# A change to a kernel

A Trainium2 kernel in raw Bass. Each change is traced through the code before it is run; then its result is given, and at the end why.

## The inputs

From the reference program:

~~~python
kernel_name = 'mk_gnn_resnorm_d1_gnn_r8_82d4e1'
~~~

The reference program's inputs, by name, type and shape:

~~~text
x: float32 [12500, 128]
src: int32 [200000]
dst: int32 [200000]
edge_attr_42: float32 [200000, 42]
edge_weight: float32 [200000]
node_vec: float32 [12500]
L0_gnn_w_rel1: float32 [10, 128, 128]
L0_gnn_root1: float32 [128, 128]
L0_gnn_b1: float32 [128]
L0_gnn_w_rel2: float32 [10, 128, 128]
L0_gnn_root2: float32 [128, 128]
L0_gnn_b2: float32 [128]
~~~

## The kernel

This version passes the check below. Parts that the changes do not touch are left out, as marked.

~~~python
import concourse.bass as bass
from concourse import mybir
from contextlib import ExitStack
F32 = mybir.dt.float32
BF16 = mybir.dt.bfloat16
I32 = mybir.dt.int32
U32 = mybir.dt.uint32
ALU = mybir.AluOpType
ACT = mybir.ActivationFunctionType
AX = mybir.AxisListType
N = 12500
E = 200000
C = 128
R = 10
MSG = 42
TYPE0 = 16
P = 128
GT = 8
# ... lines 19 to 29 left out
NBLOCK = -(-N // P)
# ... lines 31 to 38 left out
LASTE = E - (NGROUP - 1) * GE
LASTP = LASTE // GT
TE = U * GE
XR = 4
# ... lines 43 to 45 left out
def general_path(nc, ctx, branch_sems, x, src, dst, edge_attr, w_rel1, root1, b1, w_rel2, root2, b2, out, table1, table2,
# ... lines 47 to 49 left out
    with mem:
        def sb(name, shape, dt=F32):
            return mem.enter_context(nc.sbuf_tensor("g_" + name, shape, dt))
        def sem(name):
            shared = next(free, None)
            return ctx.enter_context(nc.semaphore("g_" + name)) if shared is None else shared
        ident = sb("ident", [P, P])
# ... lines 57 to 90 left out
        x_in = sb("x_in", [P, XR, C])
        h_s = sb("h_s", [P, 2, P])
        y_out = sb("y_out", [P, 2, RC])
        rows = sb("rows", [P, U, GT, C])
        wall = [rows[:, 0:2, :, :].rearrange("p s j c -> p (s j) c")[:, 0:R, :], sb("wall1", [P, R, C])]
        idx_s = sb("idx_s", [P, U, GT], U32)
        hit = sb("hit", [P, U, GT, W], BF16)
        hit_typ = sb("hit_typ", [P, U, GT, R], BF16)
# ... lines 99 to 107 left out
        S = room[:, 0:2 * GT * W].rearrange("p (q j w) -> p q j w", q=2, j=GT)
# ... lines 109 to 114 left out
        ps_agg = mem.enter_context(nc.psum_tensor("g_ps_agg", [P, 512], F32))
        ps_cnt = mem.enter_context(nc.psum_tensor("g_ps_cnt", [P, 512], F32))
        ps_y = [mem.enter_context(nc.psum_tensor(f"g_ps_y{k}", [P, 512], F32)) for k in range(3)]
# ... lines 118 to 129 left out
        attr_used = sem("attr_used")
# ... lines 131 to 139 left out
        x_loaded = [sem(f"x_loaded{r}") for r in range(XR)]
        xt_ready = sem("xt_ready")
        xt_done = sem("xt_done")
        y_ready = sem("y_ready")
        y_taken = sem("y_taken")
# ... lines 145 to 148 left out
        idx_ready = sem("idx_ready")
# ... lines 150 to 154 left out
        hit_ready = sem("hit_ready")
        cnt_ready = sem("cnt_ready")
        cnt_done = sem("cnt_done")
        S_ready = sem("S_ready")
        agg_ready = sem("agg_ready")
        agg_done = sem("agg_done")
        own = sem("own")
        held = sem("held")
# ... lines 163 to 185 left out
        def load_attr(eng, i, last=False, done=None):
# ... lines 187 to 276 left out
            def load_x(b, r):
                n = LASTN if isinstance(b, int) and b == NBLOCK - 1 else P
                sp.dma_start(x_in[0:n, r, :], x[bass.ds(b * P, n), :]).then_inc(x_loaded[r], 16)
# ... lines 280 to 365 left out
            def take_xt(b, q, n, used):
                act.wait_ge(xt_ready, b + 1)
                if used is not None:
                    act.wait_ge(root_ready, used)
                a_.copy(h_s[:, q, 0:n], ps_xt[q][:, 0:n]).then_inc(xt_done, 1)
# ... lines 371 to 407 left out
            def next_indices(l, i, s):
                act.wait_ge(agg_ready, i * U + (l * NGROUP + s + 1))
                if l == 0 and s == 0:
                    act.wait_ge(typed, i + 2)
                give_indices(i * U + (U + s), s)
            def relu(u, last=False):
                n = P + LASTN if last else 2 * P
                a_.activation(h_s[:, :, :].rearrange("p q n -> p (q n)")[:, 0:n], acc[:, bass.ds(u * (2 * P), n)],
                              ACT.Relu).then_inc(relu_done, 1)
# ... lines 417 to 445 left out
            def root_of_variance(u):
                act.wait_ge(fin_z, u + 2)
                a_.activation(std[:, :], mv[:, :, 1], ACT.Sqrt, bias=eps[:, 0:1]).then_inc(fin_std, 1)
# ... lines 449 to 474 left out
            def turn_x(w, r, n=P, first=False):
                w, r = w + r // XR, r % XR
                q = r % 2
                pe.wait_ge(x_loaded[r], w * 16 + 16)
                if not first:
                    pe.wait_ge(xt_done, w * XR + (r - 1))
                t_.transpose(ps_xt[q][:, 0:n], x_in[0:n, r, :], ident[0:n, 0:n]).then_inc(xt_ready, 1)
# ... lines 482 to 513 left out
            def count(slot):
                for j in range(GT):
                    last = t_.matmul(counts, lhsT=hit_typ[:, slot, j, :], rhs=hit[:, slot, j, :],
                                     start=(j == 0), stop=(j == GT - 1))
                return last
# ... lines 519 to 619 left out
        def general_dve(dve):
            v_ = nc.vector
            steps = [0]
            def link(ins):
                steps[0] += 1
                ins.then_inc(own, 1)
                dve.wait_ge(own, steps[0])
# ... lines 627 to 665 left out
            G_ = NGROUP
# ... lines 667 to 691 left out
            def bc1(ap, n, w):
                return ap.rearrange("p (u w) -> p u w", u=1).to_broadcast([P, n, w])
# ... lines 694 to 752 left out
            def add_counts(g):
                win = count_window(row_count, g)
                dve.wait_ge(cnt_ready, g + 1)
                dve.wait_ge(cnt_done, g + 1)
                v_.tensor_tensor(win, counts, win, ALU.add).then_inc(cnt_done, 1)
# ... lines 758 to 763 left out
            def make_S(i, s):
                return v_.tensor_tensor(S[:, s % 2, :, :], hit[:, s, :, :], bc(tiles(c_t, i * U + s), GT, W),
                                        ALU.mult)
            def add_sums(l, i, s):
                g = i * U + s
                base = dve.value_load(row_base[0:1, bass.ds(g, 1)], min_val=0, max_val=N - 1)
                dve.wait_ge(agg_ready, g + (l * NGROUP + 1))
                dve.wait_ge(agg_done, g + (l * NGROUP + 1))
                win = acc[:, bass.ds(base, W)]
                v_.tensor_tensor(win, sums, win, ALU.add).then_inc(agg_done, 1)
# ... lines 774 to 917 left out
PER = 7
LAPS = NBLOCK // PER
OCTS = 2 * NBLOCK
QUADS = 2 * OCTS
TPAD = 8 * OCTS
# ... lines 923 to 930 stand in the diff
HALFT = E - FULLT * P
NATF = (CHUNKS - 1) * P
OFFMAX = QWIN - TWIN
TOPMAX = RN - QWIN - 3 * P
# ... lines 935 to 939 left out
def gnn_kernel(nc, x, src, dst, edge_attr, w_rel1, root1, b1, w_rel2, root2, b2, out, table1, table2,
               type_row, row_scratch):
    ctx = ExitStack()
    with ctx:
        def sb(name, shape, dt=F32):
            return ctx.enter_context(nc.sbuf_tensor(name, shape, dt))
        def ps(name):
            return ctx.enter_context(nc.psum_tensor(name, [P, 512], F32))
        def sem(name):
            return ctx.enter_context(nc.semaphore(name))
# ... lines 950 to 955 left out
        turned = sem("turned")
# ... lines 957 to 963 left out
        held = sem("held")
# ... lines 965 to 967 left out
        attr_used = sem("attr_used")
        typ_step = sem("typ_step")
        typ_ready = sem("typ_ready")
        typ_turned = sem("typ_turned")
        typ_taken = sem("typ_taken")
# ... lines 973 to 981 stand in the diff
        fold_read = sem("fold_read")
        fold_done = sem("fold_done")
        x_loaded = [sem(f"x_loaded{k}") for k in range(PER)]
        xt_ready = sem("xt_ready")
        xt_taken = sem("xt_taken")
        rc_turned = sem("rc_turned")
        rc_step = sem("rc_step")
        rc_done = sem("rc_done")
        y_ready = sem("y_ready")
        y_taken = sem("y_taken")
# ... lines 992 to 998 left out
        fin_std = sem("fin_std")
# ... lines 1000 to 1007 stand in the diff
            nc, ctx, branch_sems, x, src, dst, edge_attr, w_rel1, root1, b1, w_rel2, root2, b2, out, table1, table2,
            type_row, row_scratch)
        ident = sb("ident", [P, P])
        iota_c = sb("iota_c", [P, TCOL])
# ... lines 1012 to 1016 left out
# ... lines 1017 to 1024 stand in the diff
        nat_d = sb("nat_d", [P, CHUNKS, P])
        nat_r = sb("nat_r", [P, CHUNKS, P])
        idx_t = sb("idx_t", [P, TPAD], U32)
# ... lines 1028 to 1036 stand in the diff
        flag_i = sb("flag_i", [1, 1], I32)
        sorted_p = sb("sorted_p", [P, 1])
# ... lines 1039 to 1041 left out
        typ_p = sb("typ_p", [P, 2 * GT])
# ... lines 1043 to 1055 stand in the diff
        x_in = sb("x_in", [P, PER, C])
        xt_s = sb("xt_s", [P, P])
        prod = sb("prod", [P, R + 4, C])
        z_s = sb("z_s", [P, C])
        h_s = sb("h_s", [P, C])
        o_s = sb("o_s", [P, C])
        stats = sb("stats", [P, 6])
        mv = sb("mv", [P, 2])
# ... lines 1064 to 1073 stand in the diff
        def laps(eng, singly=1):
            for start, end in [(0, 1), (1, LAPS - singly), *((n, n + 1) for n in range(LAPS - singly, LAPS))]:
                if end - start == 1:
                    yield start, start == 0, end == LAPS
# ... lines 1078 to 1088 left out
        def bc1(ap, n, w):
            return ap.rearrange("p (u w) -> p u w", u=1).to_broadcast([P, n, w])
# ... lines 1091 to 1137 left out
        def _(sp):
# ... lines 1139 to 1157 left out
            def load_x(l, b, k):
                n = block_rows(b)
                ap = (x, htab)[l]
                sp.dma_start(x_in[0:n, k, :], ap[bass.ds(b * P, n), :]).then_inc(x_loaded[k], 16)
# ... lines 1162 to 1169 left out
            for k in range(PER):
                load_x(0, k, k)
            sp.wait_ge(flags_done, 1)
            fast = sp.value_load(flag_i[0:1, 0:1], min_val=0, max_val=1)
            with sp.If(fast < 1):
# ... lines 1175 to 1180 stand in the diff
                    sp.dma_start(htab[bass.ds(b * P, n), :], h_s[0:n, :]).then_inc(h_saved, 16)
                for i, first, last in laps(sp, singly=2):
                    for k in range(PER):
                        s = i * PER + k
                        if not last:
                            sp.wait_ge(attr_used, s + 1)
# ... lines 1187 to 1198 stand in the diff
                for k in range(PER):
                    load_x(1, k, k)
                def load_resid(b):
                    n = block_rows(b)
                    sp.wait_ge(red_done, b + NBLOCK)
                    sp.dma_start(prod[0:n, R + 2, :], x[bass.ds(b * P, n), :]).then_inc(resid_in, 16)
                def save_out(b):
                    n = block_rows(b)
                    sp.wait_ge(fin_out, b + 1)
                    sp.dma_start(out[bass.ds(b * P, n), :], o_s[0:n, :]).then_inc(out_saved, 16)
# ... lines 1209 to 1221 stand in the diff
                sp.wait_ge(out_saved, 16 * NBLOCK)
        @blk.scalar
        def _(act):
            a_ = nc.scalar
# ... lines 1226 to 1247 left out
            with act.If(fast > 0):
                def give_indices(col, slot):
                    a_.copy(idx_s[:, slot, :], idx_t[:, bass.ds(col * GT, GT)]).then_inc(idx_ready, 1)
                def next_indices(l, i, o, last):
                    g = i * (2 * PER) + o
                    if last and o >= PER:
                        if l == 0:
                            act.wait_ge(agg_ready, g * 2 + 2)
                            give_indices(o - PER, o % PER)
                    else:
                        act.wait_ge(agg_ready, g * 2 + (l * QUADS + 2))
# ... lines 1259 to 1269 stand in the diff
                        act.wait_ge(h_saved, b * 16)
                    a_.activation(h_s[:, :], z_s[:, :], ACT.Relu).then_inc(relu_done, 1)
                def root_of_variance(b):
                    act.wait_ge(fin_z, b + 1)
                    a_.activation(std[:, :], mv[:, 1:2], ACT.Sqrt, bias=eps[:, 0:1]).then_inc(fin_std, 1)
                def take_block(l, b, at):
                    bb = b + l * NBLOCK
                    act.wait_ge(rc_done, bb + 1)
                    if not (l == 0 and isinstance(b, int) and b == 0):
                        act.wait_ge(red_done, bb)
                    for q in range(3):
                        act.wait_ge(y_ready, bb * 3 + (q + 1))
                        for c in range(min(4, R - 4 * q)):
                            r = 4 * q + c
# ... lines 1284 to 1318 stand in the diff
            pe.wait_ge(consts_done, NCONST)
            for n, nat in enumerate((nat_s, nat_r)):
                pe.wait_ge(nat_ready, n + 1)
                for q, bank in enumerate(tp_bank):
                    if n:
                        pe.wait_ge(turn_taken, q + 1)
                    for c in range(min(4, CHUNKS - 4 * q)):
                        ins = t_.transpose(bank[:, c * P:(c + 1) * P], nat[:, 4 * q + c, :], ident[:, :])
# ... lines 1327 to 1335 left out
            with pe.If(fast > 0):
                def turn_types(s):
                    pe.wait_ge(typ_ready, s + 1)
                    for h in range(2):
                        ins = t_.matmul(ps_misc[:, h * GT:(h + 1) * GT], lhsT=typ_a[:, h, :], rhs=pick[:, :],
                                        start=True, stop=True)
                    ins.then_inc(typ_turned, 1)
                def offsets(g):
                    _, off = nc.values_load_multi_w_load_instructions(
# ... lines 1345 to 1438 stand in the diff
            steps = [0]
            def link(ins):
                steps[0] += 1
                ins.then_inc(own, 1)
                dve.wait_ge(own, steps[0])
            v_.memset(nat_s[:, CHUNKS - 1, :].bitcast(I32), 0).then_inc(pad_set, 1)
# ... lines 1445 to 1451 left out
            for q, bank in enumerate(tp_bank):
                n = min(4 * P, TPAD - 4 * P * q)
                dve.wait_ge(turned, q + 1)
                ins = v_.tensor_copy(idx_t[:, 4 * P * q:4 * P * q + n], bank[:, 0:n])
                ins.then_inc(turn_taken, 1)
            dve.wait_ge(turn_taken, 4)
            dve.sem_inc(idx_done, 1)
            dve.wait_ge(dst_in, 48)
# ... lines 1460 to 1470 stand in the diff
                dve.wait_ge(turned, 4 + q + 1)
                v_.tensor_copy(rel_t[:, 4 * P * q:4 * P * q + n], bank[:, 0:n]).then_inc(turn_taken, 1)
            dve.wait_ge(turn_taken, 8)
            link(v_.memset(rel_t[:, TILES:TPAD], PADDST))
# ... lines 1475 to 1517 left out
            link(v_.tensor_copy(fourth[:, :], ident[:, 0:R]))
            for c in range(1, 4):
                link(v_.tensor_tensor(fourth[:, :], fourth[:, :], ident[:, 32 * c:32 * c + R], ALU.add))
            link(v_.tensor_tensor(p16[:, 8:16], p16[:, 8:16], p16[:, 0:8], ALU.mult))
# ... lines 1522 to 1528 stand in the diff
                                   *((s, 16) for s in attr_in + x_loaded), *((s, 16 * GT) for s in rows_in)):
                    dve.wait_ge(done, full)
# ... lines 1531 to 1539 stand in the diff
                    dve.wait_ge(attr_in[k], full)
                    a = attr[:, k, :, TYPE0:TYPE0 + R]
                    v_.tensor_reduce(out=amax[:, :], in_=a, op=ALU.max, axis=AX.X).then_inc(typ_step, 1)
                    dve.wait_ge(typ_step, s * 3 + 1)
                    v_.tensor_tensor(ahit[:, :, :], a, bc(amax[:, :], 2 * GT, R), ALU.is_equal).then_inc(attr_used, 1)
                    dve.wait_ge(attr_used, s + 1)
# ... lines 1546 to 1552 left out
                    for h in range(2):
                        t8 = typ_p[:, h * GT:(h + 1) * GT].rearrange("p (u j) -> p u j", u=1).to_broadcast([P, 16, GT])
                        ins = v_.scalar_tensor_tensor(out=typ_a[:, h, :].rearrange("p (a j) -> p a j", j=GT), in0=t8,
                                                      scalar=-float(R), in1=spread[:, :, :], op0=ALU.add, op1=ALU.mult)
                    ins.then_inc(typ_ready, 1)
                def take_types(s):
                    cols = bass.ds(s * (2 * GT), 2 * GT)
                    dve.wait_ge(typ_turned, s + 1)
                    v_.tensor_copy(typ_t[:, cols], ps_misc[:, 0:2 * GT])
                    v_.scalar_tensor_tensor(out=comb_t[:, cols], in0=rel_t[:, cols], scalar=float(R),
                                            in1=ps_misc[:, 0:2 * GT], op0=ALU.mult, op1=ALU.add
                                            ).then_inc(typ_taken, 1)
                def make_hits(g, sl):
                    cols = bass.ds(g * GT, GT)
                    v_.tensor_tensor(hit[:, sl, :, :], bc1(iota_w, GT, TWIN), bc(rel_t[:, cols], GT, TWIN),
                                     ALU.is_equal)
# ... lines 1569 to 1578 stand in the diff
                        pos_i[0:1, bass.ds(g * 2, 2)], engines=(DVE_,), min_val=0, max_val=RN - 1,
                        skip_runtime_bounds_check_because=IN_RANGE)
                    return pos
                def tile_places(g):
                    _, off = nc.values_load_multi_w_load_instructions(
# ... lines 1584 to 1608 stand in the diff
                    over, begin = ring[:, :, RN:RING], ring[:, :, 0:QWIN]
                    v_.tensor_tensor(cnt_ring[:, 0:QWIN], cnt_ring[:, 0:QWIN], cnt_ring[:, RN:RING], ALU.add)
                    v_.tensor_tensor(begin, begin, over, ALU.add).then_inc(fold_read, 1)
                    dve.wait_ge(fold_read, n + 1)
# ... lines 1613 to 1632 stand in the diff
                    dve.wait_ge(y_taken, bb * 3 + 6)
                    if l == 0:
                        if not (isinstance(b, int) and b == 0):
# ... lines 1636 to 1642 left out
                    v_.tensor_reduce(out=z_s[:, :], in_=prod[:, lo:hi, :].rearrange("p r o -> p o r"), op=ALU.add,
                                     axis=AX.X).then_inc(red_done, 1)
# ... lines 1645 to 1650 left out
                def normalise(b):
# ... lines 1652 to 1659 left out
                dve.wait_ge(bias_in, 32)
# ... lines 1661 to 1669 stand in the diff
                    for i, first, last in laps(dve):
# ... lines 1671 to 1715 stand in the diff
_INS = ['x', 'src', 'dst', 'edge_attr_42', 'L0_gnn_w_rel1', 'L0_gnn_root1', 'L0_gnn_b1',
# ... lines 1717 to 1736 left out
~~~

## The check

Each version is built for the chip and then run in the instruction-level simulator with its race detector on. The run must end, and the outputs must be finite and agree with the reference within bounds. A version can fail by a data race, a semaphore race, a deadlock, NaN or inf, wrong values, a read of memory that it has not written, or a refusal by the build. The simulator fills memory that was never written with NaN and refuses most reads of bytes that still belong to an earlier tile. The race detector takes semaphore waits and drains, with what follows from them, as order. Queue order serves between TensorE's matmuls and transposes, except in the row-tile case below; on another engine it does not order a compute instruction's write after an earlier compute instruction's read, whatever the distance. It also counts as data races, when nothing orders them, two engines on one PSUM bank and 32-partition quadrant, reads included; two matmuls from different row tiles of one tiling mode into one bank and quadrant; and two Pool instructions in which different Q7 cores both read or both write the same 16 partitions, the cores being counted from each operand's start partition. A wait on an engine's compute instruction covers its earlier compute instructions. Most reads of SBUF or PSUM bytes last written under another tensor's name are refused, padding included.

## Change 1, to the kernel above

~~~diff
--- before.py
+++ after.py
@@ -923,8 +923,10 @@
 CHUNKS = -(-TILES // P)
 TWIN = 14
 TCOL = TWIN * R
-QWIN = 51
+QWIN = 44
 QCOL = QWIN * R
+CCOL = QCOL
+RCOL = CCOL + 4 * TWIN
 RN = PER * P
 RING = RN + QWIN
 FULLT = E // P
@@ -973,9 +975,7 @@
         idx_ready = sem("idx_ready")
         rows_in = [sem(f"rows_in{k}") for k in range(PER)]
         hit_ready = sem("hit_ready")
-        cnt_ready = sem("cnt_ready")
-        cnt_half = sem("cnt_half")
-        cnt_taken = sem("cnt_taken")
+        cnt_step = sem("cnt_step")
         S_ready = sem("S_ready")
         agg_ready = sem("agg_ready")
         agg_taken = sem("agg_taken")
@@ -1000,8 +1000,7 @@
         fin_out = sem("fin_out")
         out_saved = sem("out_saved")
         NCONST = 10
-        branch_sems = [attr_used, typ_step, typ_ready, typ_turned, typ_taken, idx_ready, hit_ready, cnt_ready,
-                       cnt_half, cnt_taken, S_ready, agg_ready, agg_taken, fold_read, fold_done, xt_ready, xt_taken, rc_turned,
+        branch_sems = [attr_used, typ_step, typ_ready, typ_turned, typ_taken, idx_ready, hit_ready, cnt_step, S_ready, agg_ready, agg_taken, fold_read, fold_done, xt_ready, xt_taken, rc_turned,
                        rc_step, rc_done, y_ready, y_taken, ring_zeroed, red_done, relu_done, h_saved, resid_in,
                        fin_step, fin_z, fin_std, fin_out, out_saved]
         general_pool, general_sp, general_act, general_pe, general_dve = general_path(
@@ -1017,8 +1016,12 @@
         zero_b = sb("zero_b", [P, 512], BF16)
         zero_f = sb("zero_f", [P, 1])
         eps = sb("eps", [P, 1])
-        step_row = sb("step_row", [1, NBLOCK])
-        lap_row = sb("lap_row", [1, QUADS])
+        S = sb("S", [P, PER, GT, TCOL])
+        spare = S[:, :, :, :].rearrange("p a j c -> p (a j c)")
+        at = 2 * GT * TCOL
+        first_t, last_t, row_u = (spare[0:1, at + n * TPAD:at + (n + 1) * TPAD] for n in range(3))
+        lap_row = spare[0:1, at + 3 * TPAD:at + 3 * TPAD + QUADS]
+        step_row = spare[0:1, at + 3 * TPAD + QUADS:at + 3 * TPAD + QUADS + NBLOCK]
         iota_r = iota_c[:, 0:R]
         iota_w = iota_c[:, 0:TWIN]
         nat_s = sb("nat_s", [P, CHUNKS, P])
@@ -1028,9 +1031,6 @@
         rel_t = sb("rel_t", [P, TPAD])
         typ_t = sb("typ_t", [P, TPAD])
         comb_t = sb("comb_t", [P, TPAD])
-        first_t = sb("first_t", [1, TPAD])
-        last_t = sb("last_t", [1, TPAD])
-        row_u = sb("row_u", [1, TPAD])
         off_i = sb("off_i", [1, TPAD], I32)
         pos_i = sb("pos_i", [1, QUADS], I32)
         flag = sb("flag", [1, 8])
@@ -1043,13 +1043,13 @@
         typ_a = sb("typ_a", [P, 2, P], BF16)
         idx_s = sb("idx_s", [P, PER, GT], U32)
         rows = sb("rows", [P, PER, GT, C])
-        S = sb("S", [P, 2, GT, TCOL])
-        hit = sb("hit", [P, 2, GT, TWIN], BF16)
-        hit_typ = sb("hit_typ", [P, 2, GT, 32], BF16)
+        hit = sb("hit", [P, PER, GT, TWIN], BF16)
+        hit_typ = sb("hit_typ", [P, PER, GT, 32], BF16)
         ring = sb("ring", [P, R, RING])
         cnt_ring = sb("cnt_ring", [P, RING])
         fourth = sb("fourth", [P, R])
         rc_s = sb("rc_s", [P, R])
+        rc_t = sb("rc_t", [P, R])
         rc_all = sb("rc_all", [P, NBLOCK * R])
         wall = [sb(f"wall{l}", [P, R, C]) for l in range(2)]
         root = [sb(f"root{l}", [P, C]) for l in range(2)]
@@ -1064,10 +1064,8 @@
         std = sb("std", [P, 1])
         rstd = sb("rstd", [P, 1])
         PLANES = [(0, R + 2), (1, R + 4)]
-        ps_agg = [ps(f"ps_agg{q}") for q in range(2)]
+        ps_agg = [ps(f"ps_agg{q}") for q in range(4)]
         ps_y = [ps(f"ps_y{k}") for k in range(3)]
-        ps_iota = ps("ps_iota")
-        ps_cnt = ps("ps_cnt")
         ps_misc = ps("ps_misc")
         tp_bank = [*ps_y, ps_misc]
         htab = table2[0:N, :]
@@ -1175,6 +1173,11 @@
                 sp.wait_ge(clean, 1)
                 general_sp(sp)
             with sp.If(fast > 0):
+                def x_turned(l, b):
+                    if isinstance(b, int) and b == 0:
+                        sp.wait_ge(xt_ready, l + 1)
+                    else:
+                        sp.wait_ge(y_ready, b * 3 + l * (NBLOCK * 3))
                 def save_h(b):
                     n = block_rows(b)
                     sp.wait_ge(relu_done, b + 1)
@@ -1187,12 +1190,12 @@
                             if not isinstance(i, int):
                                 sp.sem_inc(held, 1)
                             load_attr(s + PER, k, last=isinstance(s, int) and s + PER == NBLOCK - 1)
-                        if not (first and k == 0):
-                            if not (last and k > 0):
-                                sp.wait_ge(xt_ready, s)
-                                load_x(0, s + (PER - 1), (k - 1) % PER)
-                        if not (first and k < 2):
-                            save_h(s - 2)
+                        if not (first and k == 0) and not (last and k > 0):
+                            x_turned(0, s - 1)
+                            load_x(0, s + (PER - 1), (k - 1) % PER)
+                        if not (first and k < 3):
+                            save_h(s - 3)
+                save_h(NBLOCK - 3)
                 save_h(NBLOCK - 2)
                 save_h(NBLOCK - 1)
                 sp.wait_ge(h_saved, 16 * NBLOCK)
@@ -1209,13 +1212,15 @@
                 for i, first, last in laps(sp):
                     for k in range(PER):
                         s = i * PER + k
-                        if not (first and k == 0):
-                            if not (last and k > 0):
-                                sp.wait_ge(xt_ready, s + NBLOCK)
-                                load_x(1, s + (PER - 1), (k - 1) % PER)
-                            load_resid(s - 1)
+                        if not (first and k == 0) and not (last and k > 0):
+                            x_turned(1, s - 1)
+                            load_x(1, s + (PER - 1), (k - 1) % PER)
                         if not (first and k < 2):
-                            save_out(s - 2)
+                            load_resid(s - 2)
+                        if not (first and k < 3):
+                            save_out(s - 3)
+                load_resid(NBLOCK - 2)
+                save_out(NBLOCK - 3)
                 load_resid(NBLOCK - 1)
                 save_out(NBLOCK - 2)
                 save_out(NBLOCK - 1)
@@ -1259,11 +1264,9 @@
                         if not isinstance(i, int):
                             act.sem_inc(held, 1)
                         give_indices(g + PER, o % PER)
-                def take_xt(l, b):
-                    act.wait_ge(xt_ready, b + (l * NBLOCK + 1))
-                    if not (l == 0 and isinstance(b, int) and b == 0):
-                        act.wait_ge(y_ready, b * 3 + l * NBLOCK * 3)
-                    a_.copy(xt_s[:, :], ps_misc[:, P:2 * P]).then_inc(xt_taken, 1)
+                def take_first_x(l):
+                    act.wait_ge(xt_ready, l + 1)
+                    a_.copy(xt_s[:, :], ps_y[2][:, 3 * C:4 * C]).then_inc(xt_taken, 1)
                 def relu(b):
                     act.wait_ge(red_done, b + 1)
                     if not (isinstance(b, int) and b == 0):
@@ -1284,35 +1287,32 @@
                             ins = a_.activation(prod[:, 2 + r, :], ps_y[q][:, c * C:(c + 1) * C], ACT.Copy,
                                                 scale=rc_s[:, r:r + 1])
                         if q == 2:
+                            if not (isinstance(b, int) and b == NBLOCK - 1):
+                                a_.copy(xt_s[:, :], ps_y[2][:, 3 * C:4 * C])
                             ins = a_.copy(prod[:, 1, :], ps_y[2][:, 2 * C:3 * C])
                         ins.then_inc(y_taken, 1)
                     a_.copy(ring[:, :, at * P:(at + 1) * P], zero_f[:, 0:1].rearrange("p (a u) -> p a u", a=1)
                             .to_broadcast([P, R, P])).then_inc(ring_zeroed, 1)
+                def finish(l, b):
+                    if l == 0:
+                        relu(b)
+                    else:
+                        root_of_variance(b)
                 for l in range(2):
+                    take_first_x(l)
                     for i, first, last in laps(act):
                         for k in range(PER):
                             s = i * PER + k
                             next_indices(l, i, 2 * k, last)
-                            if not (first and k == 0):
-                                take_xt(l, s - 1)
+                            if not (first and k < 3):
+                                finish(l, s - 3)
+                            next_indices(l, i, 2 * k + 1, last)
                             if not (first and k < 2):
-                                if l == 0:
-                                    relu(s - 2)
-                                else:
-                                    root_of_variance(s - 2)
-                            next_indices(l, i, 2 * k + 1, last)
-                            if not (first and k == 0):
-                                take_block(l, s - 1, (k - 1) % PER)
-                    take_xt(l, NBLOCK - 1)
-                    if l == 0:
-                        relu(NBLOCK - 2)
-                    else:
-                        root_of_variance(NBLOCK - 2)
-                    take_block(l, NBLOCK - 1, (NBLOCK - 1) % PER)
-                    if l == 0:
-                        relu(NBLOCK - 1)
-                    else:
-                        root_of_variance(NBLOCK - 1)
+                                take_block(l, s - 2, (k - 2) % PER)
+                    finish(l, NBLOCK - 3)
+                    for b in (NBLOCK - 2, NBLOCK - 1):
+                        take_block(l, b, b % PER)
+                        finish(l, b)
         @blk.tensor
         def _(pe):
             t_ = nc.tensor
@@ -1345,94 +1345,88 @@
                         off_i[0:1, bass.ds(g * GT, GT)], engines=(PE_,), min_val=0, max_val=OFFMAX,
                         skip_runtime_bounds_check_because=IN_RANGE)
                     return off
-                def count(g, sl):
-                    pe.wait_ge(hit_ready, g + 1)
-                    pe.wait_ge(cnt_taken, g + 1)
-                    for h in range(2):
-                        ins = t_.matmul(ps_cnt[:, h * 64:h * 64 + 4 * TWIN],
-                                        lhsT=hit_typ[:, sl, 4 * h:4 * h + 4, :].rearrange("p c r -> p (c r)"),
-                                        rhs=hit[:, sl, 4 * h:4 * h + 4, :].rearrange("p c w -> p (c w)"),
-                                        start=True, stop=True)
-                    ins.then_inc(cnt_ready, 1)
-                def aggregate(l, i, o, off, last):
+                def turn_counts(bank, at, k):
+                    return t_.matmul(bank[:, at:at + R], lhsT=cnt_ring[:, k * P:(k + 1) * P], rhs=fourth[:, :],
+                                     start=True, stop=True)
+                def count(bank, sl, h):
+                    t_.matmul(bank[:, CCOL:RCOL],
+                              lhsT=hit_typ[:, sl, 4 * h:4 * h + 4, :].rearrange("p c r -> p (c r)"),
+                              rhs=hit[:, sl, 4 * h:4 * h + 4, :].rearrange("p c w -> p (c w)"),
+                              start=True, stop=True)
+                def aggregate(l, i, o, off, last, rc=None):
                     g = i * (2 * PER) + (l * OCTS + o)
                     pe.wait_ge(S_ready, g + 1)
                     pe.wait_ge(rows_in[o % PER], rows_there(l, i, o, last))
                     for h in range(2):
+                        bank = ps_agg[o % 2 * 2 + h]
                         pe.wait_ge(agg_taken, g * 2 + (h + 1))
-                        t_.matmul(ps_agg[h][:, 0:QCOL], lhsT=zero_b[:, 0:P], rhs=zero_b[:, 0:QCOL],
+                        if l == 0:
+                            if h == 0:
+                                pe.wait_ge(hit_ready, g + 1)
+                            count(bank, o % PER, h)
+                            if h == 0 and rc is not None:
+                                pe.wait_ge(agg_taken, rc[1] + 4)
+                                turn_counts(bank, RCOL, rc[0])
+                        t_.matmul(bank[:, 0:QCOL], lhsT=zero_b[:, 0:P], rhs=zero_b[:, 0:QCOL],
                                   start=True, stop=False)
                         for c in range(4):
                             j = 4 * h + c
-                            ins = t_.matmul(ps_agg[h][:, bass.ds(off[j] * R, TCOL)], lhsT=rows[:, o % PER, j, :],
-                                            rhs=S[:, o % 2, j, :], start=False, stop=(c == 3))
+                            ins = t_.matmul(bank[:, bass.ds(off[j] * R, TCOL)], lhsT=rows[:, o % PER, j, :],
+                                            rhs=S[:, o % PER, j, :], start=False, stop=(c == 3))
                         ins.then_inc(agg_ready, 1)
-                def turn_x(l, b, k, types=None):
-                    pe.wait_ge(x_loaded[k], (b - k) // PER * 16 + (l * LAPS + 1) * 16 if isinstance(b, int) else
-                               l * LAPS * 16 + types[1] * 16 + 16)
-                    pe.wait_ge(xt_taken, b + (l * NBLOCK + 1))
-                    if l == 0 and types[0] is not None:
-                        pe.wait_ge(typ_taken, types[0])
-                    t_.transpose(ps_misc[:, P:2 * P], x_in[:, k, :], ident[:, :]).then_inc(xt_ready, 1)
-                def turn_counts(b, k, octs):
-                    pe.wait_ge(xt_taken, b + 2)
-                    pe.wait_ge(cnt_taken, octs + 1)
-                    pe.sem_inc(held, 1)
-                    t_.matmul(ps_misc[:, 300:300 + R], lhsT=cnt_ring[:, k * P:(k + 1) * P], rhs=fourth[:, :],
-                              start=True, stop=True).then_inc(rc_turned, 1)
-                def transform(l, b, k, quads):
+                def turn_x(k, there):
+                    pe.wait_ge(x_loaded[k], there)
+                    return t_.transpose(ps_y[2][:, 3 * C:4 * C], x_in[:, k, :], ident[:, :])
+                def transform(l, b, k, quads, there=None):
                     bb = b + l * NBLOCK
-                    pe.wait_ge(agg_taken, quads + (l * QUADS + 2))
+                    pe.wait_ge(agg_taken, quads + (l * QUADS + 4))
                     for q in range(3):
                         pe.wait_ge(y_taken, bb * 3 + (q + 1))
+                        if q == 2 and there is not None:
+                            turn_x((k + 1) % PER, there)
                         for c in range(min(4, R - 4 * q)):
                             r = 4 * q + c
                             ins = t_.matmul(ps_y[q][:, c * C:(c + 1) * C], lhsT=ring[:, r, k * P:(k + 1) * P],
                                             rhs=wall[l][:, r, :], start=True, stop=True)
                         if q == 2:
-                            pe.wait_ge(xt_taken, bb + 2)
+                            if isinstance(b, int) and b == 0:
+                                pe.wait_ge(xt_taken, l + 1)
                             ins = t_.matmul(ps_y[q][:, 2 * C:3 * C], lhsT=xt_s[:, :], rhs=root[l][:, :],
                                             start=True, stop=True)
                         ins.then_inc(y_ready, 1)
                 for l in range(2):
                     if l == 0:
                         turn_types(0)
+                        pe.wait_ge(typ_taken, 1)
+                        turn_types(1)
                     else:
                         pe.wait_ge(rc_done, NBLOCK)
+                        pe.wait_ge(y_taken, NBLOCK * 3 + 3)
+                    turn_x(0, l * (LAPS * 16) + 16).then_inc(xt_ready, 1)
                     pe.wait_ge(weights_in[l], 32)
                     for i, first, last in laps(pe):
                         for k in range(PER):
                             s = i * PER + k
-                            more = l == 0 and not (last and k == PER - 1)
-                            if more:
-                                if first and k < 2:
-                                    pe.wait_ge(typ_taken, s + 1)
-                                else:
-                                    pe.wait_ge(rc_done, s - 1)
-                                turn_types(s + 1)
-                            elif l == 0:
-                                pe.wait_ge(rc_done, s - 1)
-                            for h in range(2):
-                                o = 2 * k + h
-                                off = offsets(i * (2 * PER) + o)
-                                if l == 0:
-                                    count(i * (2 * PER) + o, o % 2)
-                                aggregate(l, i, o, off, last)
-                                if h == 0 and not (first and k == 0):
-                                    turn_x(l, s - 1, (k - 1) % PER,
-                                           (s + 2 if more else s + 1, i if k > 0 else i - 1))
-                            if not (first and k == 0):
-                                if k == 1 and not first:
-                                    pe.wait_ge(fold_done, i + l * (LAPS - 1))
-                                if l == 0:
-                                    turn_counts(s - 1, (k - 1) % PER, s * 2 + 1)
-                                transform(l, s - 1, (k - 1) % PER, s * 4 + 2)
-                    if l == 0:
-                        pe.wait_ge(rc_done, NBLOCK - 1)
-                    turn_x(l, NBLOCK - 1, PER - 1, (None, LAPS - 1))
-                    if l == 0:
-                        turn_counts(NBLOCK - 1, PER - 1, OCTS)
-                    transform(l, NBLOCK - 1, PER - 1, QUADS)
+                            behind = not (first and k < 2)
+                            if l == 0 and not (last and k >= PER - 2):
+                                pe.wait_ge(typ_taken, s + 2)
+                                turn_types(s + 2)
+                            if k == 2 and not first:
+                                pe.wait_ge(fold_done, i + l * (LAPS - 1))
+                            off = offsets(i * (2 * PER) + 2 * k)
+                            aggregate(l, i, 2 * k, off, last, ((k - 2) % PER, s * 4 - 2) if behind else None)
+                            if behind:
+                                transform(l, s - 2, (k - 2) % PER, s * 4 - 2,
+                                          (i if k > 0 else i - 1) * 16 + (l * LAPS * 16 + 16))
+                            off = offsets(i * (2 * PER) + 2 * k + 1)
+                            aggregate(l, i, 2 * k + 1, off, last)
+                    for b in (NBLOCK - 2, NBLOCK - 1):
+                        if l == 0:
+                            pe.wait_ge(agg_taken, QUADS + 4)
+                            if b == NBLOCK - 1:
+                                pe.wait_ge(rc_done, b)
+                            turn_counts(ps_misc, 300, b % PER).then_inc(rc_turned, 1)
+                        transform(l, b, b % PER, QUADS, (l + 1) * LAPS * 16 if b < NBLOCK - 1 else None)
         @blk.vector
         def _(dve):
             v_ = nc.vector
@@ -1460,11 +1454,10 @@
             link(v_.tensor_copy(nat_d[:, :, :], nat_d[:, :, :].bitcast(I32)))
             v_.tensor_tensor(nat_r[:, :, :], nat_d[:, :, :], nat_d[:, :, 0:1].to_broadcast([P, CHUNKS, P]),
                              ALU.subtract).then_inc(nat_ready, 1)
-            rising = S[:, :, :, :].rearrange("p a j c -> p (a j c)")[:, 0:CHUNKS * (P - 1)]
+            rising = spare[:, 0:CHUNKS * (P - 1)]
             rising = rising.rearrange("p (k c) -> p k c", k=CHUNKS)
             link(v_.tensor_tensor(rising, nat_d[:, :, 1:P], nat_d[:, :, 0:P - 1], ALU.is_ge))
-            link(v_.tensor_reduce(out=sorted_p[:, 0:1], in_=S[:, :, :, :].rearrange("p a j c -> p (a j c)")
-                                  [:, 0:CHUNKS * (P - 1)], op=ALU.min, axis=AX.X))
+            link(v_.tensor_reduce(out=sorted_p[:, 0:1], in_=spare[:, 0:CHUNKS * (P - 1)], op=ALU.min, axis=AX.X))
             dve.sem_inc(nat_ready, 1)
             for q, bank in enumerate(tp_bank):
                 n = min(4 * P, TPAD - 4 * P * q)
@@ -1522,7 +1515,6 @@
             link(v_.tensor_reduce(out=pm[:, 0:1], in_=p16[:, 8:16], op=ALU.add, axis=AX.X))
             link(v_.tensor_scalar(spread[:, :, :], bc(iota_c[:, 0:16], 16, GT), pm[:, 0:1], -1.0, ALU.is_equal,
                                   ALU.mult))
-            link(v_.tensor_copy(ps_iota[:, 0:TCOL], iota_c[:, :]))
             fast = dve.value_load(flag_i[0:1, 0:1], min_val=0, max_val=1)
             with dve.If(fast < 1):
                 for done, full in ((weights_in[0], 32), (weights_in[1], 32), (bias_in, 32), (ring_clear, 1),
@@ -1531,9 +1523,7 @@
                 dve.sem_inc(clean, 1)
                 general_dve(dve)
             with dve.If(fast > 0):
-                dve.sem_inc(agg_taken, 2)
-                dve.sem_inc(cnt_taken, 1)
-                dve.sem_inc(xt_taken, 1)
+                dve.sem_inc(agg_taken, 4)
                 dve.sem_inc(y_taken, 3)
                 dve.sem_inc(ring_zeroed, 4)
                 def make_types(s, use, k, full):
@@ -1569,10 +1559,8 @@
                     v_.tensor_tensor(hit_typ[:, sl, :, 0:R],
                                      bc1(iota_r, GT, R), bc(typ_t[:, cols], GT, R), ALU.is_equal
                                      ).then_inc(hit_ready, 1)
-                def make_S(l, g, sl):
-                    if not (l == 0 and isinstance(g, int) and g < 2):
-                        dve.wait_ge(agg_ready, g * 2 + (l * QUADS - 2))
-                    v_.tensor_tensor(S[:, sl, :, :], bc1(ps_iota[:, 0:TCOL], GT, TCOL),
+                def make_S(g, sl):
+                    v_.tensor_tensor(S[:, sl, :, :], bc1(iota_c[:, :], GT, TCOL),
                                      bc(comb_t[:, bass.ds(g * GT, GT)], GT, TCOL), ALU.is_equal).then_inc(S_ready, 1)
                 def places(g):
                     _, pos = nc.values_load_multi_w_load_instructions(
@@ -1584,25 +1572,36 @@
                         off_i[0:1, bass.ds(g * GT, GT)], engines=(DVE_,), min_val=0, max_val=OFFMAX,
                         skip_runtime_bounds_check_because=IN_RANGE)
                     return off
-                def add_counts(g, pos, off):
+                def add_counts(q, bank, h, pos, off):
+                    dve.wait_ge(cnt_step, q)
+                    for c in range(4):
+                        win = cnt_ring[32 * c:32 * c + R, bass.ds(pos[h] + off[4 * h + c], TWIN)]
+                        at = CCOL + c * TWIN
+                        ins = v_.tensor_tensor(win, bank[32 * c:32 * c + R, at:at + TWIN], win, ALU.add)
+                    ins.then_inc(cnt_step, 1)
+                def take_counts(b, k, turned):
+                    v_.tensor_scalar(rc_t[:, :], turned, 1.0, None, ALU.max).then_inc(rc_step, 1)
+                    v_.memset(cnt_ring[:, k * P:(k + 1) * P], 0.0)
+                    dve.wait_ge(rc_step, b * 3 + 1)
+                    v_.reciprocal(rc_t[:, :], rc_t[:, :]).then_inc(rc_step, 1)
+                    dve.wait_ge(rc_step, b * 3 + 2)
+                    dve.sem_inc(held, 1)
+                    v_.tensor_copy(rc_all[:, bass.ds(b * R, R)], rc_t[:, :]).then_inc(rc_step, 1)
+                def add_oct(l, i, o, behind, k):
+                    g = i * (2 * PER) + o
+                    pos = places(g)
+                    off = tile_places(g) if l == 0 else None
                     for h in range(2):
-                        if h == 0:
-                            dve.wait_ge(cnt_ready, g + 1)
-                            dve.wait_ge(cnt_taken, g + 1)
-                        else:
-                            dve.wait_ge(cnt_half, g + 1)
-                        for c in range(4):
-                            win = cnt_ring[32 * c:32 * c + R, bass.ds(pos[h] + off[4 * h + c], TWIN)]
-                            at = h * 64 + c * TWIN
-                            ins = v_.tensor_tensor(win, ps_cnt[32 * c:32 * c + R, at:at + TWIN], win, ALU.add)
-                        ins.then_inc(cnt_taken if h else cnt_half, 1)
-                def add_sums(l, g, pos):
-                    for h in range(2):
-                        q = g * 2 + (l * QUADS + h)
+                        q = g * 2 + h
+                        bank = ps_agg[o % 2 * 2 + h]
+                        dve.wait_ge(agg_taken, q + (l * QUADS + 4))
+                        dve.wait_ge(agg_ready, q + (l * QUADS + 1))
+                        if l == 0:
+                            add_counts(q, bank, h, pos, off)
+                            if h == 0 and behind is not None:
+                                take_counts(behind, (k - 2) % PER, bank[:, RCOL:RCOL + R])
                         win = ring[:, :, bass.ds(pos[h], QWIN)]
-                        dve.wait_ge(agg_taken, q + 2)
-                        dve.wait_ge(agg_ready, q + 1)
-                        v_.tensor_tensor(win, ps_agg[h][:, 0:QCOL].rearrange("p (n r) -> p r n", r=R), win, ALU.add
+                        v_.tensor_tensor(win, bank[:, 0:QCOL].rearrange("p (n r) -> p r n", r=R), win, ALU.add
                                          ).then_inc(agg_taken, 1)
                 def fold(l, i):
                     n = i + (l * (LAPS - 1) - 1)
@@ -1613,20 +1612,13 @@
                     v_.memset(cnt_ring[:, RN:RING], 0.0)
                     v_.memset(over, 0.0).then_inc(fold_done, 1)
                     dve.wait_ge(fold_done, n + 1)
-                def reciprocals(l, b, k):
+                def give_reciprocals(l, b):
                     bb = b + l * NBLOCK
                     dve.wait_ge(y_taken, bb * 3 + 3)
-                    cols = bass.ds(b * R, R)
                     if l == 0:
-                        dve.wait_ge(rc_turned, b + 1)
-                        v_.tensor_scalar(rc_s[:, :], ps_misc[:, 300:300 + R], 1.0, None, ALU.max).then_inc(rc_step, 1)
-                        dve.wait_ge(rc_step, b * 2 + 1)
-                        v_.reciprocal(rc_s[:, :], rc_s[:, :]).then_inc(rc_step, 1)
-                        dve.wait_ge(rc_step, b * 2 + 2)
-                        v_.memset(cnt_ring[:, k * P:(k + 1) * P], 0.0)
-                        v_.tensor_copy(rc_all[:, cols], rc_s[:, :]).then_inc(rc_done, 1)
-                    else:
-                        v_.tensor_copy(rc_s[:, :], rc_all[:, cols]).then_inc(rc_done, 1)
+                        dve.wait_ge(rc_step, b * 3 + 3)
+                    dve.sem_inc(held, 1)
+                    v_.tensor_copy(rc_s[:, :], rc_all[:, bass.ds(b * R, R)]).then_inc(rc_done, 1)
                 def add_up(l, b):
                     bb = b + l * NBLOCK
                     lo, hi = PLANES[l]
@@ -1661,9 +1653,12 @@
                 make_types(0, 0, 0, 16)
                 make_types(1, 0, 1, 16)
                 take_types(0)
+                make_types(2, 0, 2, 16)
                 dve.wait_ge(typ_taken, 1)
-                make_hits(0, 0)
-                make_S(0, 0, 0)
+                for o in range(2):
+                    make_hits(o, o)
+                    make_S(o, o)
+                take_types(1)
                 for l in range(2):
                     if l == 1:
                         dve.wait_ge(ring_zeroed, NBLOCK + 4)
@@ -1671,45 +1666,45 @@
                         for k in range(PER):
                             s = i * PER + k
                             if k == 1 and not first:
-                                dve.wait_ge(agg_taken, s * 4 + (l * QUADS + 2))
+                                dve.wait_ge(agg_taken, s * 4 + (l * QUADS + 4))
                                 if l == 0:
-                                    dve.wait_ge(cnt_taken, s * 2 + 1)
+                                    dve.wait_ge(cnt_step, s * 4)
                                 fold(l, i)
+                            if l == 0:
+                                dve.wait_ge(typ_taken, s + 2 if not (last and k == PER - 1) else NBLOCK)
+                                if not (last and k >= PER - 2):
+                                    take_types(s + 2)
                             for h in range(2):
                                 o = 2 * k + h
-                                g = i * (2 * PER) + o
-                                end = last and o == 2 * PER - 1
-                                if not end:
-                                    if h and l == 0:
-                                        dve.wait_ge(typ_taken, s + 2)
+                                g = i * (2 * PER) + o + 2
+                                if not (last and k == PER - 1):
                                     if l == 0:
-                                        make_hits(g + 1, (o + 1) % 2)
-                                    make_S(l, g + 1, (o + 1) % 2)
+                                        make_hits(g, (o + 2) % PER)
+                                    make_S(g, (o + 2) % PER)
                                 elif l == 0:
-                                    make_S(1, 0, 0)
-                                if h == 0 and l == 0 and not (last and k == PER - 1):
-                                    take_types(s + 1)
-                                pos = places(g)
-                                if l == 0:
-                                    add_counts(g, pos, tile_places(g))
+                                    make_S(h, h)
                                 if h == 0:
                                     dve.wait_ge(ring_zeroed, s + (l * NBLOCK + 1))
-                                add_sums(l, g, pos)
+                                add_oct(l, i, o, s - 2 if h == 0 and not (first and k < 2) else None, k)
                                 if h == 0:
-                                    if l == 0 and not (last and k >= PER - 2):
-                                        ahead, full = (k + 2) % PER, (k + 2) // PER
-                                        tail = isinstance(i, int) and i * PER + k + 2 == NBLOCK - 1
-                                        make_types(s + 2, None, ahead, (i + full) * 16 + (32 if tail else 16))
                                     if not (first and k < 2):
-                                        add_up(l, s - 2)
-                            if not (first and k == 0):
-                                reciprocals(l, s - 1, (k - 1) % PER)
-                            if l == 1 and not (first and k < 2):
-                                normalise(s - 2)
-                    add_up(l, NBLOCK - 2)
-                    if l == 1:
-                        normalise(NBLOCK - 2)
-                    reciprocals(l, NBLOCK - 1, PER - 1)
+                                        give_reciprocals(l, s - 2)
+                                    if l == 0 and not (last and k >= PER - 3):
+                                        ahead, full = (k + 3) % PER, (k + 3) // PER
+                                        tail = isinstance(i, int) and i * PER + k + 3 == NBLOCK - 1
+                                        make_types(s + 3, None, ahead, (i + full) * 16 + (32 if tail else 16))
+                                    if not (first and k < 3):
+                                        add_up(l, s - 3)
+                            if l == 1 and not (first and k < 3):
+                                normalise(s - 3)
+                    for b in (NBLOCK - 2, NBLOCK - 1):
+                        if l == 0:
+                            dve.wait_ge(rc_turned, b - (NBLOCK - 3))
+                            take_counts(b, b % PER, ps_misc[:, 300:300 + R])
+                        give_reciprocals(l, b)
+                        add_up(l, b - 1)
+                        if l == 1:
+                            normalise(b - 1)
                     add_up(l, NBLOCK - 1)
                     if l == 1:
                         normalise(NBLOCK - 1)
~~~

### Trace

1. The hunks in order.
   - Constants: QWIN 51 to 44, so QCOL=440, CCOL=440, RCOL=440+56=496.
   - Semaphores: `cnt_ready`, `cnt_half` and `cnt_taken` become `cnt_step`; `branch_sems` is shortened.
   - SBUF: `S` grows from 2 to 7 slots. `step_row`, `lap_row`, `first_t`, `last_t`, `row_u` become views of it. `hit` and `hit_typ` get 7 slots; `rc_t` is new.
   - PSUM: `ps_agg` has 4 banks; `ps_iota` and `ps_cnt` go.
   - SP: `x_turned`; saves and residual loads move back a block.
   - ACT: `take_first_x` replaces `take_xt`; later x blocks are copied in `take_block`.
   - PE: counts go to the aggregation bank and transposed x to `ps_y[2][:, 3C:4C]`; transform lags by two blocks.
   - DVE: `rising` on `spare`; `ps_iota` copy removed; initial increments changed; `add_oct`, `take_counts`, `give_reciprocals`; main loop reordered.

2. Sizes. NBLOCK=98, LAPS=14, OCTS=196, QUADS=392, TPAD=1568. `turn_counts` ends at column 496+10=506, inside a 512-column bank. There are 4+3+1=8 PSUM banks. `spare` has 7*8*140=7840 elements, and the last view ends at 2240+4704+392+98=7434. `rising` takes 13*127=1651, below the first view at 2240. Net SBUF growth is 22400+1120+2560+40 added, less 20776+280+28, about 5 KB. The whole total cannot be formed, since allocations are left out.

3. `S` as scratch and then as data. The first `make_S` calls write slots 0 and 1, elements 0 to 2239, then slot 2, which covers the start of `first_t`. Are the old views still read then? Their readers are in setup lines left out. Only `off_i` and `pos_i` appear in the printed loop, and those are separate tensors. Nothing printed shows a late reader.

4. `make_S` lost its `agg_ready` wait. At oct g it writes slot (g+2)%7, last used by oct g-5. DVE's `add_oct` for g-5 waited for `agg_ready` of both halves, so the matmuls reading that slot are over. The same holds for `hit` and `hit_typ` in layer 0, whose count matmuls come earlier in those aggregates.

5. Aggregation banks. Quad q uses bank q%4. PE waits `agg_taken` at q+1 and DVE starts it at 4, so q+1 means q-3 quads were added, through q-4. That is the same bank's last user. `count` and `turn_counts` each use `start=True` in columns apart from 0:440, then the zeroing matmul clears the bits. By the Trainium skill's PSUM page only bits are cleared, so the finished count columns keep their data. This ordering works.

6. `cnt_step`: `add_counts` waits for q and adds one, so its own previous update of `cnt_ring` is complete. Each half handles four partition groups, and its last instruction increments. `take_counts` clears the `cnt_ring` block after PE's transposed product; `agg_ready` of the same quad covers that earlier matmul.

7. Types, first trips. DVE makes 0 and 1, takes 0, makes 2. PE turns 0, waits `typ_taken` 1, turns 1. At s=0 it waits `typ_taken` 2, met by `take_types(1)`, and turns 2. At s, `make_types(s+3)` waits for `(i+full)*16+16`, right for that slot's lap. The tail is s=94, i=13, k=3, where `i` is an int, and it uses 32. No cycle appears.

8. Transposed x, middle trip. `transform(l, s-2)` transposes block s-1 into `ps_y[2]` after `y_taken` reaches bb*3+3. For bb>0 this waits for the previous block's third increment. ACT's `a_.copy(xt_s[:, :], ps_y[2][:, 3 * C:4 * C])` precedes the incrementing copy, so it is covered. Loads count correctly: block 1 at s=2 needs x_loaded[1] at 16, and block 97 needs 14*16.

9. Transposed x, first trip, layer 0. PE runs `turn_x(0, ...).then_inc(xt_ready, 1)` into `ps_y[2][:, 3C:4C]`. ACT's `take_first_x` waits `xt_ready` 1, copies those columns to `xt_s`, and increments `xt_taken`. Is that read finished before PE next writes the bank?

   At s=2, PE calls `transform(0, 0, 0, 6, 16)`. It waits `agg_taken` 10, then `y_taken` 1, 2 and 3 in turn. All three are met by DVE's initial `dve.sem_inc(y_taken, 3)`. At q=2 it runs `turn_x((k + 1) % PER, there)`, which waits only x_loaded[1] at 16, an initial SP load. Its transpose writes the very same columns. The two wall matmuls for r=8 and 9 follow into the bank. Only after those comes `if isinstance(b, int) and b == 0: pe.wait_ge(xt_taken, l + 1)`. The wait stands after the write it would have to guard.

10. Could another chain order ACT's copy first? `agg_taken` 10 needs DVE's adds of quads 0 to 5. DVE waits there on `agg_ready`, `cnt_step`, `typ_taken`, and `ring_zeroed` up to 3, which DVE's own initial 4 meets. `rows_in` up to oct 4 is in the first fill: the first `next_indices` supplies oct 7, since it gives `g + PER`. Those first gathers therefore do not follow an ACT index copy issued after `take_first_x`. The ACT body in the branch is printed, and it gives no index between `take_first_x` and that call. SP's `x_turned(0, 0)` waits on `xt_ready`, not on ACT. `rc_done`, `red_done` and `relu_done` for this block come later. No printed chain reaches `xt_taken` before the transpose.

11. Consequence: the ACT read of `ps_y[2]` and the PE write of the same columns have no order. A late copy would take block 1 as block 0, and any overlap is a bank access by two engines. The PSUM page calls such overlap `PSUM_COLLISION` even for disjoint columns. Even with a comfortable gap in time, nothing orders the pair.

12. Layer 1 repeats it: `y_taken` 297 was already needed before its first `turn_x`, so `transform(1, 0)` passes `bb*3+3`=297 at once. Its `xt_taken` 2 wait also follows the second transpose.

13. Remaining places. ACT rewrites `xt_s` in `take_block` after `y_ready` bb*3+3, so the root matmul has read it. `rc_s` is rewritten after `y_taken` bb*3+3, so ACT's scaled reads of the previous block are over. At the end, PE waits `rc_done` 97 before reusing `ps_misc` columns 300:310, which covers the earlier `take_counts`. These hold.

14. Weighing: setup lifetimes and the space total are partly hidden and show no fault. The unordered pair in step 9 is on every run of the fast branch, at block 0 of layer 0, before any output is compared. The forecast is a data race on `ps_y[2]` between the second x transpose and ACT's first copy.

Verdict before the run: it fails with a data race (chance of passing: 7 in 100).

### Result

The version failed with a data race.

~~~text
PsumBankConflict: PSUM bank conflict (core 0): PE WRITE(ps_y2) and the earlier Activation READ(ps_y2) both use PSUM bank 6, partitions 0-31, and nothing orders them: the earlier instruction is Activation instruction #10 and engine PE is only synchronized with Activation instructions through #9.
Prior Instruction I-4581 : ACT TensorCopy wait:S[xt_ready]>=1 out=[dt.float32@xt_s_set:[[128, 128], [1, 128]]] in=[dt.float32@ps_y2_set+384:[[512, 128], [1, 128]]]  update:S[xt_taken]++1
Current Instruction I-8007 :  PE Matmult wait:S[x_loaded1]>=16 out=[dt.float32@ps_y2_set+384:[[512, 128], [1, 128]]] in=[dt.float32@ident_set:[[128, 128], [1, 128]], dt.float32@x_in_set+128:[[896, 128], [1, 128]]] start_tensor_calc=True stop_tensor_calc=True is_transpose=True tile_size=(128, 128) tile_position=(0, 0) 
~~~

## Trying a fix

Step 9 found it. PE Matmult I-8007 waits only `x_loaded1` at 16 and rewrites `ps_y2` from column 384 while Activation copy I-4581, instruction #10, has no order before it; PE knows Activation only through #9. The `xt_taken` wait must precede `turn_x`, in both layers.

~~~diff
--- before.py
+++ after.py
@@ -1383,4 +1383,6 @@
                     for q in range(3):
                         pe.wait_ge(y_taken, bb * 3 + (q + 1))
+                        if q == 2 and isinstance(b, int) and b == 0:
+                            pe.wait_ge(xt_taken, l + 1)
                         if q == 2 and there is not None:
                             turn_x((k + 1) % PER, there)
@@ -1390,6 +1392,4 @@
                                             rhs=wall[l][:, r, :], start=True, stop=True)
                         if q == 2:
-                            if isinstance(b, int) and b == 0:
-                                pe.wait_ge(xt_taken, l + 1)
                             ins = t_.matmul(ps_y[q][:, 2 * C:3 * C], lhsT=xt_s[:, :], rhs=root[l][:, :],
                                             start=True, stop=True)
~~~

The moved wait orders the first copy before the second transpose and the wall matmuls in that bank, and still precedes the root matmul. `take_first_x` waits only for `xt_ready`, already signalled by PE, so no cycle forms; counts 1 and 2 stay right and no space is added. Later blocks are covered by `y_taken`. The remaining risk is a second fault hidden behind this early one, such as a left-out reader of the `S` views. A pass is likely. Chance of passing: 82 in 100.

The patched version passed the check.

The pass confirms the reported pair as the fault and the forecast; the patched version was not run on a chip. The patch cures the fault: one wait, moved ahead of `turn_x`, orders ACT's first copy before PE's write in both layers. The two wall matmuls that now stand behind it write the same bank, so no order is needless and no part of the change is lost. Layer 0 and layer 1 were not tested apart.

## Why change 1 failed

The deciding rule is the PSUM page's of the Trainium skill: a TensorE write and a ScalarE read must not meet on one bank and quadrant. Before change 1, `turn_x` itself waited `xt_taken`. On a chip an overlap raises `PSUM_COLLISION` with wrong read data, and a late copy would take block 1; the waits on PE's path to s=2 do not order that copy.

The trace in hindsight. The forecast before the run was right. Step 9 decided it, with step 10 ruling out another order. Step 8 fails at one trip: "For bb>0 this waits for the previous block's third increment", with ACT's `xt_s` copy said to be covered by it. At bb=98 the previous block is 97, for which `b == NBLOCK - 1` skips that copy, so 297 does not cover the read that matters there, that of `take_first_x(1)`; step 12 has this right. Step 10's first fill of gathers rested partly on left-out lines; the message bears out its conclusion. Its `ring_zeroed` "up to 3" is one too many: quads 0 to 5 end with oct 2, at s=1, where DVE waits for 2; the initial 4 meets either. Step 12's layer 1 repeat was never reported on its own, and the patched version closes it with the same wait, `l + 1` = 2. The hidden setup lifetimes and space total of steps 2 and 3 did not stop the patched version.

To carry over. When a PSUM region takes over a hand-off, check that its reader is ordered before another engine's next write to that bank and 32-partition quadrant, especially at the first trip, where a counter given a head start by the kernel is met without the reader having run.
